# A change to a kernel

A Trainium2 kernel in raw Bass. Each change is traced through the code before it is run; then its result is given, and at the end why.

## The inputs

From the reference program:

~~~python
kernel_name = 'mk_xattn_ffn_d4_seqx_r8_3784f4'
~~~

The reference program's inputs, by name, type and shape:

~~~text
x: float32 [8, 256, 128]
ctx_1024: float32 [8, 512, 128]
fside_BxS2_0: float32 [8, 512]
mask_Bx1xSxS2_ik0: int32 [8, 1, 256, 512]
mask_BxS2_bf1: bool [8, 512]
L0_ffn_router_w: float32 [16, 128]
L0_ffn_router_b: float32 [16]
L0_ffn_w1: float32 [512, 128]
L0_ffn_b1: float32 [512]
L0_ffn_w2: float32 [128, 512]
L0_ffn_b2: float32 [128]
L1_xattn_Wv: float32 [128, 128]
L1_xattn_Wk: float32 [128, 128]
L1_xattn_Wq: float32 [128, 128]
L1_xattn_Wo: float32 [128, 128]
L1_xattn_bo: float32 [128]
L1_ffn_norm1_w: float32 [128]
L1_ffn_w1: float32 [512, 128]
L1_ffn_act_scale: float32 [1]
L1_ffn_act_bias: float32 [1]
L1_ffn_norm2_w: float32 [512]
L1_ffn_w2: float32 [128, 512]
L2_xattn_Wq: float32 [1024, 128]
L2_xattn_Wkv: float32 [2048, 128]
L2_xattn_Wout: float32 [128, 1024]
L2_xattn_b_out: float32 [128]
L2_ffn_wqkv: float32 [2, 128, 1536]
L2_ffn_q_scale: float32 [2, 64]
L2_ffn_k_scale: float32 [2, 64]
L2_ffn_wo: float32 [2, 512, 128]
L2_ffn_ln_g: float32 [2, 128]
L2_ffn_ln_b: float32 [2, 128]
L2_ffn_w1: float32 [2, 128, 682]
L2_ffn_b1: float32 [2, 682]
L2_ffn_w2: float32 [2, 341, 128]
L2_ffn_b2: float32 [2, 128]
L3_xattn_wq: float32 [128, 128]
L3_xattn_bq: float32 [128]
L3_xattn_wk: float32 [128, 128]
L3_xattn_bk: float32 [128]
L3_xattn_wv: float32 [128, 128]
L3_xattn_bv: float32 [128]
L3_xattn_wo: float32 [128, 128]
L3_xattn_bo: float32 [128]
L3_ffn_clip_x: float32 [1]
L3_ffn_clip_down: float32 [1]
L3_ffn_w_gate: float32 [352, 128]
L3_ffn_w_up: float32 [352, 128]
L3_ffn_w_down: float32 [128, 352]
~~~

## The kernel

This version passes the check below. Parts that the changes do not touch are left out, as marked.

~~~python
import numpy as np
import concourse.bass as bass
from concourse import mybir
from contextlib import ExitStack
F32 = mybir.dt.float32
BF16 = mybir.dt.bfloat16
I32 = mybir.dt.int32
U8 = mybir.dt.uint8
ACT = mybir.ActivationFunctionType
ALU = mybir.AluOpType
AX = mybir.AxisListType
P = 128
B = 8
D = 128
S = 256
KV = 512
TPB = S // P
CPB = KV // P
NT = B * TPB
PAIRS = B // 2
AHEAD = 2
HEADS = 16
# ... lines 23 to 26 left out
        self.sem = ctx.enter_context(nc.semaphore(name))
        self.before = 0
    def after(self, n):
        return self.sem, n + self.before
class Ring:
# ... lines 32 to 47 left out
    def empty(self, i, u, m):
        s, n = self.at(i, u, m)
        return self.drained[s].after(n + 1)
# ... lines 51 to 59 left out
class Machine:
    def __init__(self, nc, ctx, dram):
# ... lines 62 to 76 left out
        self.parts_split = sig("parts_split")
# ... lines 78 to 93 left out
        self.passed = sig("passed")
# ... lines 95 to 116 left out
        self.zeroed = sig("zeroed")
        self.h_moved = sig("h_moved")
        self.step = sig("step")
        self.act_step = sig("act_step")
        self.pool_step = sig("pool_step")
# ... lines 122 to 132 left out
def load_constants(m, ctx):
# ... lines 134 to 138 left out
    at = 0
# ... lines 140 to 144 left out
    with nc.Block() as block:
# ... lines 146 to 156 left out
        def _(pool):
            for s in m.signals:
                if s is not m.loaded:
                    pool.sem_inc(s.sem, 2)
    for s in m.signals:
        s.before += 32 if s is m.loaded else 2
class Norm:
    def __init__(self, m, ctx, tiles, tag, buffers=2, dummies=0):
        self.m, self.tiles = m, tiles
        self.st = sbuf(m, ctx, f"st_{tag}", [P, tiles, 6])
        self.mv = sbuf(m, ctx, f"mv_{tag}", [P, tiles, 2])
        self.ve = sbuf(m, ctx, f"ve_{tag}", [P, tiles])
# ... lines 169 to 178 stand in the diff
            dve.sem_inc(m.passed.sem, 1)
            for j in js:
# ... lines 181 to 187 stand in the diff
                                  ALU.subtract, ALU.mult).then_inc(m.normed.sem, 1)
    def pool(self, pool, b):
        m, half = self.m, self.tiles // 2
        for w in range(2):
            pool.wait_ge(*m.var_eps.after(2 * b + w + 1))
            pool.tensor_tensor(self.rs[:, w * half:w * half + half], self.ve[:, w * half:w * half + half],
                               m.consts["minus_half"][:, 0:half], ALU.pow).then_inc(m.row_rstd.sem, 1)
    def close(self, steps):
        m, t = self.m, self.tiles
        for s, n in ((m.row_stats, t), (m.row_moments, t), (m.var_eps, 2), (m.row_rstd, 2), (m.normed, t)):
            s.before += n * steps
def l0_cross_attention(m):
    nc, d, x, k = m.nc, m.dram, m.x, m.consts
    with ExitStack() as ctx:
        sb = lambda name, shape, dt=F32: sbuf(m, ctx, f"{name}_l0x", shape, dt)
        norm = Norm(m, ctx, NT, "l0x", buffers=1)
        ctxT = sb("ctxT", [P, (B + 1) * KV])
        rows = sb("rows", [P, (B + 1) * CPB, D])
        xnT = sb("xnT", [P, (B + 2) * S])
        xs = [sb(f"xs{u}", [P, S]) for u in range(2)]
        nmax, sums, inv = sb("nmax", [P, 2, TPB]), sb("sums", [P, 2, TPB]), sb("inv", [P, 2, TPB])
        probs = [sb(f"probs{j}", [P, KV]) for j in range(TPB)]
        pT = [sb(f"pT{j}", [P, CPB, P]) for j in range(TPB)]
        TURNS = NT // 4
        ring = Ring([psum(m, ctx, f"ring{n}_l0x", [P, 512]) for n in range(2)], m.filled, m.drained, 0, lead=TURNS)
        first = lambda f: (0, 0, f - ring.lead)
        s_ps = [psum(m, ctx, f"s_ps{j}_l0x", [P, KV]) for j in range(TPB)]
        t_ps = [psum(m, ctx, f"t_ps{j}_l0x", [P, KV]) for j in range(TPB)]
        y_ps = [psum(m, ctx, f"y_ps{u}_l0x", [P, TPB * D]) for u in range(2)]
        with nc.Block() as block:
            @block.sync
            def _(sp):
                for b in range(B + 1):
                    if b >= 2:
                        sp.wait_ge(*m.streamed[b % 2].after(32 * (b // 2)))
                    sp.dma_start(ctxT[:, b * KV:(b + 1) * KV], d["ctxT"][:, b * KV:(b + 1) * KV]).then_inc(m.streamed[b % 2].sem, 16)
                    sp.dma_start(rows[:, b * CPB:(b + 1) * CPB, :], d["ctx"][b * KV:(b + 1) * KV, :].rearrange("(c p) d -> p c d", p=P))\
# ... lines 225 to 228 left out
            def _(pool):
                pool.memset(xnT[:, B * S:], 0.0).then_inc(m.zeroed.sem, 1)
                norm.pool(pool, 0)
            @block.vector
            def _(dve):
                norm.vector(dve, 0, 0, lambda j: x[:, j, :])
# ... lines 235 to 239 left out
                with dve.Fori(0, PAIRS) as i:
                    for u in range(2):
# ... lines 242 to 250 left out
                        for j in range(TPB):
                            ins = dve.scalar_tensor_tensor(out=x[:, TPB * b + j, :], in0=y_ps[u][:, j * D:(j + 1) * D],
                                                           scalar=inv[:, u, j:j + 1], in1=x[:, TPB * b + j, :],
                                                           op0=ALU.mult, op1=ALU.add)
# ... lines 255 to 257 left out
            def _(act):
                turn_all(m, None, act, ring, first, None, xnT)
# ... lines 260 to 263 left out
                act.wait_ge(*m.zeroed.after(1))
                for f in range(TURNS):
                    act.wait_ge(*ring.empty(*first(f)))
                for b in range(2):
                    act.activation(xs[b][:], xnT[:, b * S:(b + 1) * S], ACT.Copy).then_inc(m.h_moved.sem, 1)
                for j in range(TPB):
                    exponential(0, 0, j)
                with act.Fori(0, PAIRS) as i:
                    for u in range(2):
                        b = 2 * i + u
                        act.activation(xs[u][:], xnT[:, bass.ds((b + 2) * S, S)], ACT.Copy).then_inc(m.h_moved.sem, 1)
# ... lines 275 to 312 left out
def turn_all(m, pe, act, ring, first, src, dst, at0=0):
    for f in range(NT // 4):
        at = first(at0 + f)
# ... lines 316 to 324 left out
def l0_block_ffn(m):
# ... lines 326 to 328 left out
    T, BT = B * S, 512
    STEPS, TS = T // BT, BT // P
    with ExitStack() as ctx:
        sb = lambda name, shape, dt=F32: sbuf(m, ctx, f"{name}_l0f", shape, dt)
        norm = Norm(m, ctx, NT, "l0f", buffers=1)
# ... lines 334 to 336 left out
        xnT = sb("xnT", [P, T])
# ... lines 338 to 343 left out
        TURNS = NT // 4
# ... lines 345 to 347 left out
        ring = Ring([psum(m, ctx, f"ring{n}_l0f", [P, BT]) for n in range(4)], m.filled, m.drained, HC // 2, lead=TURNS + 1)
        first = lambda f: (0, 0, f - ring.lead)
# ... lines 350 to 352 left out
        with nc.Block() as block:
            @block.sync
            def _(sp):
                for dst, src in ((router[:], d["L0_ffn_router_w"]), (router_b[:], d["L0_ffn_router_b"]), (w1[:], d["L0_ffn_w1"]),
                                 (b2[:], d["L0_ffn_b2"].rearrange("o (p n) -> (o p) n", n=1)),
                                 (w2[:], d["L0_ffn_w2"].rearrange("(c p) d -> p c d", p=P))):
                    sp.dma_start(dst, src).then_inc(m.loaded.sem, 16)
# ... lines 360 to 364 left out
            def _(pool):
                pool.memset(chosenT[:], 0.0).then_inc(m.zeroed.sem, 1)
                norm.pool(pool, 0)
            @block.vector
            def _(dve):
# ... lines 370 to 376 left out
                dve.wait_ge(*ring.empty(*at))
                dve.sem_inc(m.passed.sem, 1)
# ... lines 379 to 383 left out
                dve.sem_inc(m.passed.sem, 1)
# ... lines 385 to 388 left out
                for c in range(HC):
                    dve.wait_ge(*ring.empty(STEPS - 1, 0, HID + c))
                with dve.Fori(0, STEPS) as i:
                    for c in range(HC):
                        cols = hT[:, c, bass.ds(i * BT, BT)]
                        dve.wait_ge(*ring.full(i, 0, SPREAD + c))
                        dve.tensor_tensor(cols, ring.bank(0, SPREAD + c)[:], cols, ALU.mult).then_inc(ring.drains(0, SPREAD + c), 1)
                with dve.Fori(0, STEPS // 2) as i:
                    for u in range(2):
                        dve.wait_ge(*m.turned.after(2 * i + u + 1))
                        tiles = x[:, bass.ds(TS * (2 * i + u), TS), :]
# ... lines 400 to 403 left out
            def _(act):
# ... lines 405 to 411 left out
                act.wait_ge(*m.zeroed.after(1))
# ... lines 413 to 421 left out
            def _(pe):
# ... lines 423 to 426 left out
                for f in range(TURNS):
                    pe.wait_ge(*ring.empty(*first(f)))
                for j in range(NT):
                    out = ring.bank(*at[1:])[:, j * NB:(j + 1) * NB]
                    pe.matmul(out, k["ones"][0:1, :], router_b[:], start=True, stop=False)
                    ins = pe.matmul(out, xnT[:, j * P:(j + 1) * P], router[:], start=False, stop=True)
                ins.then_inc(ring.fills(*at[1:]), 1)
                with pe.Fori(0, STEPS) as i:
                    for c in range(HC):
                        pe.wait_ge(*ring.free(i, 0, HID + c))
                        pe.matmul(ring.bank(0, HID + c)[:], w1[:, c * P:(c + 1) * P], xnT[:, bass.ds(i * BT, BT)], start=True, stop=True)\
# ... lines 438 to 446 left out
                for w in range(2):
                    pe.wait_ge(*ring.empty(0, 0, CHOICE + w))
# ... lines 449 to 453 left out
                with pe.Fori(0, STEPS // 2) as i:
                    for u in range(2):
                        for c in range(HC):
                            pe.wait_ge(*ring.empty(2 * i + u, 0, SPREAD + c))
# ... lines 458 to 467 left out
        norm.close(1)
        ring.close(2 + STEPS * HC)
        for s, n in ((m.loaded, 16 * (5 + HC)), (m.step, 2 * NT + 2), (m.zeroed, 1), (m.mask_ready, 1), (m.pv_done, STEPS), (m.pv_copied, STEPS),
                     (m.turned, STEPS), (m.x_updated, STEPS)):
            s.before += n
def head_attention(m, tag, hd, wq, wk, wv, wo, bo, bq=None, bk=None, bv=None, mask=None, key_mask=None, key_bias=None):
    nc, d, x, k = m.nc, m.dram, m.x, m.consts
    small = hd == D // HEADS
    G = 4 if small else 2
    NG = HEADS // G
    W = P // G
    NK = 1 if small else NG
    VW = HEADS * W
# ... lines 481 to 486 left out
    TURNS = B * S // 512
# ... lines 488 to 490 left out
    Q = OUT + 1
    K = Q + (0 if small else HEADS * S // 512)
    V = K + (1 if small else 0)
    GROUP = V + VF
    PER = GROUP + NG
    after = {SUMS: 2, OUT: 14 if small else 9}
    after.update({SPREAD + n: 3 + DEEP + n for n in range(OUT - SPREAD)})
    after.update({K: 0} if small else {Q + n: 10 + n for n in range(V - Q)})
# ... lines 499 to 502 left out
    assert max(after[f] for f in range(Q, V)) < UNITS - DEEP and max(after[f] for f in range(GROUP)) < UNITS - 1
    with ExitStack() as ctx:
        norm = Norm(m, ctx, NT, tag, buffers=1)
# ... lines 506 to 508 left out
        wo_s = sb("wo", [P, NG, D])
        bo_s = sb("bo", [1, D])
        ctxT = [sb(f"ctxT{u}", [P, KV]) for u in range(2)]
        xnT = sb("xnT", [P, (B + 1) * S])
        q = [sb(f"q{u}", [P, HEADS, S], BF16 if small else F32) for u in range(2)]
        v = [sb(f"v{u}", [P, CPB, VW]) for u in range(2)]
        nmax = sb("nmax", [P, 2, UNITS])
        sums = sb("sums", [P, 2, TPB, HEADS])
        inv = sb("inv", [P, TPB * HEADS])
        inv_rest, nothing = sb("inv_rest", [P, TPB * HEADS]), sb("nothing", [P, TPB * HEADS])
        inv_parts = sb("inv_parts", [P, TPB, 3, HEADS], BF16)
        invT = sb("invT", [P, S], BF16)
# ... lines 521 to 527 stand in the diff
            q_all = sb("q_all", [P, (B + 1) * S])
            k_all = sb("k_all", [P, KV])
# ... lines 530 to 548 stand in the diff
            key_u8 = sb("key_u8", [P, (B + 1) * KV], U8)
            zeros += [key_u8[:, B * KV:]]
        if masked:
            mask_b = [sb(f"mask_b{u}", [P, TPB if mask is not None else 1, KV], BF16) for u in range(2)]
            minus_s = [sb(f"minus_s{n}", [P, KV]) for n in range(DEEP)]
        KBW = B * KV // P
# ... lines 555 to 568 stand in the diff
        T0 = 1 if small else 0
        s_ps = [psum(m, ctx, f"s_ps{n}_{tag}", [P, KV]) for n in range(DEEP)]
        t_ps = [psum(m, ctx, f"t_ps{n}_{tag}", [P, KV]) for n in range(2)]
        if not small:
            folds = s_ps + t_ps
            QUART = HEADS // 4
            folded_heads = lambda n: wqk[:, n // 2 * 2 * QUART + n % 2:n // 2 * 2 * QUART + 2 * QUART:2, :]
        turn = lambda i, u, f: (i, u, order.index(f))
        prepared = lambda f: first(0) if small and f == K else (0, 0, f - GROUP)
        last_turn = lambda i, u: (i - 1 + u, 1 - u)
        def bank_before(b_i, u, c):
            g = c // (G * TPB) - 2
            return turn(b_i, u, GROUP + g) if g >= 0 else turn(*last_turn(b_i, u), GROUP + NG + g)
        first = lambda f: (0, 0, f - ring.lead)
# ... lines 583 to 587 left out
        cols512 = lambda f: slice(512 * f, 512 * f + 512)
        with nc.Block() as block:
            @block.sync
            def _(sp):
                def stream(b, u):
                    sp.dma_start(ctxT[u][:], d["ctxT"][:, bass.ds(b * KV, KV)]).then_inc(m.streamed[u].sem, 16)
# ... lines 594 to 596 left out
                for dst, src in ((wk_s[:], wk), (wq_s[:], wq)):
                    sp.dma_start(dst, src.rearrange("(g p) n -> p g n", p=P)).then_inc(m.qk_loaded.sem, 16)
                for u in range(2):
                    stream(u, u)
                loads = [(wv_s[:], wv), (bo_s[:], bo)]
                if key_bias is not None:
                    loads.append((kb[:], key_bias.rearrange("o (p n) -> (o p) n", p=P)))
                if not small:
                    loads.append((wo_s[:], wo.rearrange("(g p) n -> p g n", p=P)))
                if bq is not None:
                    loads += [(bq_s[:], bq.rearrange("o (p n) -> (o p) n", n=1)),
                              (bk_s[:], bk.rearrange("o (p n) -> (o p) n", n=1))]
                if key_mask is not None:
                    loads.append((key_u8[:, 0:B * KV], key_mask[0].partition_broadcast(P)))
                for dst, src in loads:
# ... lines 612 to 618 stand in the diff
                    n += G
                if bv is not None:
                    for h in range(G):
                        sp.dma_start(bv_s[W * h:W * h + hd, :], bv[hd * h:hd * (h + 1), :])\
                            .then_inc(m.loaded.sem, 16)
                    n += G
                assert n == NLOAD
                if key_bias is not None:
                    sp.wait_ge(*m.parts_ready.after(1))
                    for r in range(3):
                        sp.dma_start(bias_rows[r:r + 1, 0:B * KV], kb_part[:, r, :]).then_inc(m.rows_moved.sem, 16)
                    sp.wait_ge(*m.rows_moved.after(48))
                def stack(i, u):
                    b = 2 * i + u + 1
                    sp.wait_ge(*m.parts_split.after(2 * b + 1))
                    for w in range(2):
# ... lines 635 to 640 stand in the diff
                            sp.dma_start(q[1 - u][64 * w + row:64 * w + row + hd, w:HEADS:2, :],
                                         parts[64 * w:64 * w + 64, of_q, KV:KV + S]).then_inc(m.stacked[1 - u].sem, 16)
                        if key_bias is not None:
                            sp.dma_start(kT[1 - u][64 * w + BIAS:64 * w + BIAS + 3, :, :],
# ... lines 645 to 650 stand in the diff
                    for u in range(2):
                        if small:
                            sp.wait_ge(*ring.full(*turn(i, u, GROUP)))
                        else:
                            sp.wait_ge(*m.scores_ready.after(UNITS * (2 * i + u + 1)))
                        stream(2 * i + u + AHEAD, u)
                        if small:
                            stack(i, u)
                for u in range(2):
                    sp.wait_ge(*m.streamed[u].after(per_load * (PAIRS + 1)))
                    if small:
# ... lines 662 to 695 stand in the diff
                    pool.wait_ge(*m.sums_inverted.after(b + 1))
                    pool.tensor_tensor(part(0), heads(inv), heads(nothing), ALU.add).then_inc(m.inv_step.sem, 1)
                    pool.wait_ge(*m.inv_step.after(3 * b + 1))
                    pool.tensor_tensor(heads(inv_rest), heads(inv), part(0), ALU.subtract).then_inc(m.inv_step.sem, 1)
                    pool.wait_ge(*m.inv_step.after(3 * b + 2))
                    pool.tensor_tensor(part(1), heads(inv_rest), heads(nothing), ALU.add).then_inc(m.inv_step.sem, 1)
# ... lines 702 to 708 stand in the diff
                    pool.wait_ge(*m.zeroed.after(NFIRST + len(later_zeros) + n))
                    pool.sem_inc(m.passed.sem, 1)
                    pool.memset(t, 1.0).then_inc(m.zeroed.sem, 1)
                pool.wait_ge(*m.zeroed.after(NFIRST + NLATER))
                pool.sem_inc(m.passed.sem, 1)
                pool.wait_ge(*m.ready_made.after(1))
                pool.sem_inc(m.passed.sem, 1)
                with pool.Fori(0, PAIRS) as i:
# ... lines 717 to 730 stand in the diff
                    dve.wait_ge(*m.turned.after(1))
                    dve.tensor_copy(bo_s[:], t_ps[0][0:1, 0:D]).then_inc(m.step.sem, 1)
                    done += 1
                if bq is not None:
                    dve.tensor_scalar(bq_s[:], bq_s[:], hd ** -0.5, None, ALU.mult).then_inc(m.step.sem, 1)
                    done += 1
                if key_bias is not None:
                    for r in range(2):
                        dve.tensor_copy(kb_part[:, r, :], kb[:]).then_inc(m.step.sem, 1)
                        dve.wait_ge(*m.step.after(done + 1))
                        dve.tensor_tensor(kb[:], kb[:], kb_part[:, r, :], ALU.subtract).then_inc(m.step.sem, 1)
                        dve.wait_ge(*m.step.after(done + 2))
                        done += 2
                    dve.tensor_copy(kb_part[:, 2, :], kb[:]).then_inc(m.step.sem, 1)
                    done += 1
                dve.wait_ge(*m.step.after(done))
# ... lines 747 to 752 stand in the diff
                        if f == SPREAD:
                            dve.wait_ge(*ring.empty(*turn(*last_turn(i, u), PER - 1)))
                        dve.wait_ge(*ring.full(*at))
                        g = 2 * (f - SPREAD)
                        og = o[1 - u][:, g:g + 2, :].rearrange("p g t -> p (g t)")
                        dve.tensor_tensor(og, ring.bank(*at[1:])[:], og, ALU.mult).then_inc(ring.drains(*at[1:]), 1)
                    if f == OUT:
                        dve.wait_ge(*ring.full(*at))
                        rows = m.x_padded[:, bass.ds(TPB * (2 * i + u), TPB), :]
                        dve.tensor_tensor(rows, ring.bank(*at[1:])[:, 0:TPB * D].rearrange("p (t d) -> p t d", d=D), rows, ALU.add)\
                            .then_inc(ring.drains(*at[1:]), 1)
                    if V <= f < GROUP:
# ... lines 765 to 768 left out
                        else:
                            c, half = divmod(f - V, VW // 512)
                            dve.tensor_copy(v[1 - u][:, c, cols512(half)], ring.bank(*at[1:])[:]).then_inc(ring.drains(*at[1:]), 1)
                def convert_mask(i, u):
# ... lines 773 to 776 left out
                    else:
                        of = key_u8[:, bass.ds(b * KV, KV)].unsqueeze(1)
# ... lines 779 to 785 left out
                for f in range(V, GROUP):
                    drain(-1, 1, f, prepared(f))
                with dve.Fori(0, PAIRS) as i:
                    for u in range(2):
                        b = 2 * i + u
                        invert_sums(b, u)
                        for n in range(UNITS + DEEP):
# ... lines 793 to 798 left out
                            if n < UNITS:
                                dve.wait_ge(*m.scores_ready.after(UNITS * b + n + 1))
                                if masked:
                                    if n == 0:
                                        dve.wait_ge(*m.mask_ready.after(b + 1))
                                    dve.sem_inc(m.passed.sem, 1)
                                    dve.tensor_tensor_reduce(out=minus_s[n % DEEP][:], in0=s_ps[n % DEEP][:],
                                                             in1=mask_b[u][:, n % TPB if mask is not None else 0, :], scale=-1.0,
                                                             scalar=3e38, op0=ALU.add, op1=ALU.min,
# ... lines 808 to 811 left out
                            if DEEP <= n:
                                for f in due[n - DEEP]:
                                    drain(i, u, f, turn(i, u, f))
# ... lines 815 to 820 left out
            def _(act):
                def drain(i, u, f, at):
# ... lines 823 to 825 left out
                    if f == SUMS:
                        act.wait_ge(*ring.full(*at))
                        act.activation(invT[0:3 * HEADS, :], ring.bank(*at[1:])[0:3 * HEADS, 0:S], ACT.Copy).then_inc(ring.drains(*at[1:]), 1)
                    if Q <= f < K:
# ... lines 830 to 833 left out
                    if K <= f < V:
                        act.wait_ge(*ring.full(*at))
                        to = k_all[:]
# ... lines 837 to 840 left out
                if small:
                    act.wait_ge(*m.loaded.after(16 * NLOAD))
                    drain(-1, 1, K, prepared(K))
# ... lines 844 to 848 left out
                for f in range(TURNS):
                    at = first(T0 + f)
                    act.wait_ge(*ring.full(*at))
                    act.activation(xnT[:, cols512(f)], ring.bank(*at[1:])[:], ACT.Copy).then_inc(ring.drains(*at[1:]), 1)
                if small:
                    act.wait_ge(*m.ready_made.after(1))
                    for f in range(TURNS):
# ... lines 856 to 860 left out
                        else:
                            act.activation(q_all[:, cols512(f)], ring.bank(*at[1:])[:], ACT.Identity, bias=bq_s[:, 0:1],
                                           scale=hd ** -0.5).then_inc(ring.drains(*at[1:]), 1)
                for f in range(V if small else Q, GROUP):
                    drain(-1, 1, f, prepared(f))
                with act.Fori(0, PAIRS) as i:
                    for u in range(2):
                        b = 2 * i + u
                        for n in range(UNITS + DEEP):
# ... lines 870 to 881 left out
                            if DEEP <= n:
                                for f in due[n - DEEP]:
                                    drain(i, u, f, turn(i, u, f))
                        for f in due[UNITS]:
                            drain(i, u, f, turn(i, u, f))
# ... lines 887 to 889 left out
            def _(pe):
# ... lines 891 to 896 left out
                def fill(i, u, f, at):
# ... lines 898 to 905 left out
                    elif f < OUT:
                        if f == SPREAD:
                            pe.wait_ge(*ring.empty(at[0], at[1], at[2] + (order.index(SUMS) - order.index(SPREAD) if i is not PAIRS else -1)))
# ... lines 909 to 913 left out
                    elif f == OUT:
                        pe.wait_ge(*ring.free(*at))
                        pe.wait_ge(*ring.empty(at[0], at[1], at[2] + (order.index(OUT - 1) - order.index(OUT) if i is not PAIRS else -1)))
# ... lines 917 to 939 left out
                    else:
# ... lines 941 to 946 left out
                        else:
                            c, half = divmod(f - V, VW // 512)
# ... lines 949 to 975 left out
                for f in range(TURNS if small else 0):
                    at = first(T0 + TURNS + f)
                    pe.wait_ge(*ring.empty(*first(T0 + f)))
# ... lines 979 to 984 left out
                for f in range(max(0, TURNS - RING), TURNS):
                    pe.wait_ge(*ring.empty(*first(T0 + f)))
                for f in range(V if small else Q, GROUP):
                    fill(-1, 1, f, prepared(f))
                for f in range(max(V, GROUP - RING), GROUP):
                    pe.wait_ge(*ring.empty(*prepared(f)))
                for n in range(DEEP):
                    scores(0, 0, n)
                with pe.Fori(0, PAIRS) as i:
                    for u in range(2):
                        b = 2 * i + u
                        for n in range(UNITS):
# ... lines 997 to 1004 left out
                            else:
                                if n + DEEP == UNITS:
                                    for f in range(max(Q, V - RING), V):
                                        pe.wait_ge(*ring.empty(*turn(i, u, f)))
# ... lines 1009 to 1011 left out
                        for f in range(max(V, GROUP - 4), GROUP):
                            pe.wait_ge(*ring.empty(*turn(i, u, f)))
# ... lines 1014 to 1037 left out
def l3_cross_attention(m):
    d = m.dram
    head_attention(m, "l3x", 8, d["L3_xattn_wq"], d["L3_xattn_wk"], d["L3_xattn_wv"], d["L3_xattn_wo"], d["L3_xattn_bo"],
                   bq=d["L3_xattn_bq"], bk=d["L3_xattn_bk"], bv=d["L3_xattn_bv"], key_bias=d["time_bias"])
def l1_bit_ffn(m):
# ... lines 1043 to 1046 left out
    TS = NT // STEPS
    EPS_NORM, EPS_Q, QMAX = 1e-8, 1e-5, 127.0
    with ExitStack() as ctx:
        sb = lambda name, shape, dt=F32: sbuf(m, ctx, f"{name}_l1f", shape, dt)
        norm = Norm(m, ctx, NT, "l1f", buffers=1)
# ... lines 1052 to 1057 left out
        small = lambda name: [sb(f"{name}{s}", [P, NT]) for s in range(2)]
# ... lines 1059 to 1075 left out
        with nc.Block() as block:
            @block.sync
            def _(sp):
                for dst, src in ((w[:, 0, :], d["L1_ffn_w1"]),
# ... lines 1080 to 1084 left out
                    sp.dma_start(dst, src).then_inc(m.loaded.sem, 16)
                sp.wait_ge(*m.loaded.after(96))
            @block.gpsimd
            def _(pool):
# ... lines 1089 to 1091 left out
                with pool.Fori(0, STEPS) as i:
                    rows = bass.ds(TS * i, TS)
                    pool.wait_ge(*m.squares_ready.after(i + 2))
                    pool.sem_inc(m.passed.sem, 1)
                    pool.tensor_tensor(rr[1][:, rows], ms[1][:, rows], k["minus_half"][:, 0:TS], ALU.pow).then_inc(m.powers_ready.sem, 1)
            @block.vector
            def _(dve):
                norm.vector(dve, 0, 0, lambda j: x[:, j, :])
                dve.wait_ge(*m.loaded.after(96))
                dve.tensor_reduce(wsum[:], w[:], AX.X, ALU.add, apply_absolute_value=True).then_inc(m.ready_made.sem, 1)
# ... lines 1102 to 1106 left out
                for n in range(2):
                    dve.tensor_scalar(w[:, n, :], w[:, n, :], wscale[:, n:n + 1], MAGIC, ALU.mult, ALU.add).then_inc(m.step.sem, 1)
                dve.wait_ge(*m.step.after(4))
                dve.tensor_scalar(w[:], w[:], MAGIC, 1.0, ALU.subtract, ALU.min).then_inc(m.step.sem, 1)
# ... lines 1111 to 1135 left out
                def round_rows(s, at, tiles, tile, r, dst, rows):
                    for j in range(tiles):
                        row = r[:, tile(j), :]
                        dve.tensor_scalar(row, row, qs[s][:, tile(j)], MAGIC, ALU.mult, ALU.add).then_inc(m.step.sem, 1)
                    dve.wait_ge(*m.step.after(at + tiles))
                    dve.tensor_scalar(dst[:, rows, :], r[:, rows, :], MAGIC, QMAX, ALU.subtract, ALU.min).then_inc(m.x_quantised.sem, 1)
# ... lines 1142 to 1160 left out
            def _(act):
# ... lines 1162 to 1169 left out
                def square_hidden(i):
                    act.wait_ge(*m.scales_ready.after(1))
                    for j in range(TS):
                        act.wait_ge(*m.scores_ready.after(TS * i + j + 1))
                        act.sem_inc(m.passed.sem, 1)
                        act.activation(h[:, bass.ds(TS * i + j, 1), :].rearrange("p t n -> p (t n)"), h_ps[j][:], ACT.Relu,
                                       scale=cc[0][:, bass.ds(TS * i + j, 1)]).then_inc(m.act_step.sem, 1)
                    rows = h[:, bass.ds(TS * i, TS), :]
                    act.wait_ge(*m.act_step.after(TS * (i + 1)))
                    act.sem_inc(m.passed.sem, 1)
                    act.activation(rows, rows, ACT.Square).then_inc(m.h_squared.sem, 1)
                    act.wait_ge(*m.h_squared.after(i + 1))
                    act.sem_inc(m.passed.sem, 1)
                    act.activation(rows, rows, ACT.Identity, scale=gain[:, 0:1], bias=offset[:, 0:1]).then_inc(m.squared_affine.sem, 1)
                    act.wait_ge(*m.squared_affine.after(i + 1))
                    act.sem_inc(m.passed.sem, 1)
# ... lines 1186 to 1239 left out
def shift_tokens(m, pe, dve, act, ring, first, hb):
    x, k = m.x, m.consts
    half, tiles = D // 2, NT // 2
    if dve is not None:
        dve.tensor_copy(hb[:, :, 0:half], x[:, :, 0:half]).then_inc(m.unshifted.sem, 1)
    for w in range(2):
        at = first(w)
# ... lines 1247 to 1255 left out
def local_attention(m, layer):
    nc, d, x, k = m.nc, m.dram, m.x, m.consts
    NH, HD = 8, 64
    INNER = NH * HD
    NG = NH // 2
# ... lines 1261 to 1264 left out
    TURN = QK + 2 * TPB
    V = TURN + 2 * TPB
# ... lines 1267 to 1269 left out
    GROUP = OUT + 1
    PER = GROUP + NG
    after = {QK: 0, QK + 1: 0, QK + 2: 1, QK + 3: 2, SUMS: 2, TURN: 2, TURN + 1: 3, TURN + 2: 3, TURN + 3: 4, SPREAD: 5,
             SPREAD + 1: 5, V: 6, V + 1: 6, OUT: 7}
# ... lines 1274 to 1276 left out
    SHIFTS, TURNS = 2, NT // 4
    AHEAD_OF_LOOP = [(0, f) for f in range(SUMS)] + [(1, f) for f in range(QK, TURN)]
    CHAIN = 3 * TPB
    with ExitStack() as ctx:
# ... lines 1281 to 1294 left out
        kT = [sb(f"kT{u}", [P, NG, S]) for u in range(2)]
# ... lines 1296 to 1298 left out
        inv, inv_rest, nothing = [sb(n, [P, TPB * NH]) for n in ("inv", "inv_rest", "nothing")]
        inv_parts = sb("inv_parts", [P, TPB, 3, HEADS], BF16)
        invT = sb("invT", [P, S], BF16)
# ... lines 1302 to 1305 left out
        ring = Ring([psum(m, ctx, f"ring{n}_l2a{layer}", [P, 512]) for n in range(RING)], m.filled, m.drained, PER,
                    lead=SHIFTS + TURNS + len(AHEAD_OF_LOOP))
        s_ps = [psum(m, ctx, f"s_ps{n}_l2a{layer}", [P, 512]) for n in range(DEEP)]
        t_ps = [psum(m, ctx, f"t_ps{n}_l2a{layer}", [P, 512]) for n in range(2)]
        first = lambda f: (0, 0, f - ring.lead)
        prepared = lambda b, f: first(SHIFTS + TURNS + AHEAD_OF_LOOP.index((b, f)))
        turn = lambda i, u, f: (i, u, order.index(f))
# ... lines 1313 to 1315 left out
        with nc.Block() as block:
# ... lines 1317 to 1325 left out
            def _(pool):
                zeros = [hT[:, B * S:], o[1][:], nothing[:], inv_parts[:], invT[:]] + [t[:] for t in q]
# ... lines 1328 to 1367 left out
            def _(dve):
# ... lines 1369 to 1439 left out
                with dve.Fori(0, PAIRS) as i:
                    for u in range(2):
                        b = 2 * i + u
                        at = lambda f: turn(i, u, f)
                        for n in range(NH + DEEP):
# ... lines 1445 to 1451 left out
                            if n < NH:
                                dve.wait_ge(*m.scores_ready.after(NH * b + n + 1))
                                dve.sem_inc(m.passed.sem, 1)
                                for j, cols in enumerate(TILES):
                                    dve.tensor_tensor_reduce(out=minus_s[n % DEEP][:, cols], in0=s_ps[n % DEEP][:, cols], in1=k["band"][:, cols],
                                                             scale=-1.0, scalar=3e38, op0=ALU.add, op1=ALU.min,
# ... lines 1458 to 1477 left out
            def _(act):
# ... lines 1479 to 1483 left out
                def drain(i, u, f, at):
# ... lines 1485 to 1489 left out
                    if TURN <= f < V and (f - TURN) % 2 == 0:
                        cols = slice((f - TURN) // 2 * P, ((f - TURN) // 2 + 1) * P)
# ... lines 1492 to 1649 left out
def gelu_ffn(m, layer):
# ... lines 1651 to 1654 left out
    T, BT = B * S, 512
    NB, TB = T // BT, BT // P
    with ExitStack() as ctx:
        sb = lambda name, shape, dt=F32: sbuf(m, ctx, f"{name}_l2f{layer}", shape, dt)
        norm = Norm(m, ctx, NT, f"l2f{layer}", buffers=1)
# ... lines 1660 to 1670 left out
        SHIFTS, TURNS = 2, NT // 4
        ring = Ring([psum(m, ctx, f"ring{n}_l2f{layer}", [P, BT]) for n in range(2 * NC)], m.filled, m.drained, NC,
                    lead=SHIFTS + TURNS)
        y_ps = [psum(m, ctx, f"y_ps{u}_l2f{layer}", [P, BT]) for u in range(2)]
        yT_ps = ring.banks[0:2]
        first = lambda f: (0, 0, f - ring.lead)
        assert PAIRS == NB
        with nc.Block() as block:
# ... lines 1679 to 1696 left out
            def _(dve):
# ... lines 1698 to 1710 left out
                with dve.Fori(0, NB // 2) as i:
                    for u in range(2):
                        n = 2 * i + u
                        dve.wait_ge(*m.turned.after(n + 1))
                        tiles = x[:, bass.ds(TB * n, TB), :]
# ... lines 1716 to 1719 left out
            def _(act):
                shift_tokens(m, None, None, act, ring, first, hb)
                act.wait_ge(*m.loaded.after(16 * NLOAD))
                for f in range(TURNS):
                    at = first(SHIFTS + f)
                    act.wait_ge(*ring.full(*at))
                    act.activation(hT[:, f * BT:(f + 1) * BT], ring.bank(*at[1:])[:], ACT.Identity, bias=lb[:, 0:1],
                                   scale=lg[:, 0:1]).then_inc(ring.drains(*at[1:]), 1)
# ... lines 1728 to 1774 left out
def l2_local_transformer(m):
    nc, x = m.nc, m.x
    with ExitStack() as ctx:
        norm = Norm(m, ctx, NT, "l2t", buffers=1, dummies=TPB)
# ... lines 1779 to 1802 left out
def l3_quantised_ffn(m):
    nc, d, x, k = m.nc, m.dram, m.x, m.consts
    I = 352
# ... lines 1806 to 1808 left out
    T = B * S
    BT = 512
    NB, TB = T // BT, BT // P
    with ExitStack() as ctx:
        sb = lambda name, shape, dt=F32: sbuf(m, ctx, f"{name}_l3f", shape, dt)
        norm = Norm(m, ctx, NT, "l3f", buffers=1)
# ... lines 1815 to 1822 left out
        top, peak, scale = sb("top", [P, 2]), sb("peak", [1, 2]), sb("scale", [P, 2])
# ... lines 1824 to 1832 left out
        with nc.Block() as block:
# ... lines 1834 to 1848 left out
            def _(dve):
# ... lines 1850 to 1916 left out
                with dve.Fori(0, NB // 2) as i:
                    for u in range(2):
# ... lines 1919 to 1923 left out
                        tiles = x[:, bass.ds(TB * n, TB), :]
# ... lines 1925 to 1954 left out
            def _(pe):
# ... lines 1956 to 1980 left out
                with pe.Fori(0, NB) as n:
                    for c, r in enumerate(ROWS):
                        if c == 0:
                            pe.wait_ge(*m.hidden_ready.after(NC * n))
                        cols = bass.ds(n * BT, BT)
# ... lines 1986 to 2026 left out
def shape_constants():
# ... lines 2028 to 2044 left out
    half = np.arange(0, 64, 2, dtype=f)
# ... lines 2046 to 2051 left out
    scale = (base[None, :] ** power[:, None]).astype(f)
    scale = np.concatenate([scale, scale], -1)
# ... lines 2054 to 2106 left out
~~~

## The check

Each version is built for the chip and then run in the instruction-level simulator with its race detector on. The run must end, and the outputs must be finite and agree with the reference within bounds. A version can fail by a data race, a semaphore race, a deadlock, NaN or inf, wrong values, a read of memory that it has not written, or a refusal by the build. The simulator fills memory that was never written with NaN and refuses most reads of bytes that still belong to an earlier tile.

## Change 1, to the kernel above

~~~diff
--- before.py
+++ after.py
@@ -169,10 +169,13 @@
         self.rs = sbuf(m, ctx, f"rs_{tag}", [P, tiles])
         self.padded = [sbuf(m, ctx, f"xn{u}_{tag}", [P, dummies + tiles, D]) for u in range(buffers)]
         self.xn = [t[:, dummies:, :] for t in self.padded]
+        self.halves = [range(w * tiles // 2, (w + 1) * tiles // 2) for w in range(2)]
     def vector(self, dve, b, u, src):
+        self.moments(dve, b, src)
+        self.scale(dve, b, u, src)
+    def moments(self, dve, b, src):
         m, half = self.m, self.tiles // 2
-        halves = [range(w * half, w * half + half) for w in range(2)]
-        for w, js in enumerate(halves):
+        for w, js in enumerate(self.halves):
             for j in js:
                 dve.bn_stats(self.st[:, j, :], src(j)).then_inc(m.row_stats.sem, 1)
             dve.wait_ge(*m.row_stats.after(half * (2 * b + w + 1)))
@@ -181,7 +184,9 @@
                 dve.bn_aggr(self.mv[:, j, :], self.st[:, j, :]).then_inc(m.row_moments.sem, 1)
             dve.wait_ge(*m.row_moments.after(half * (2 * b + w + 1)))
             dve.tensor_scalar(self.ve[:, js.start:js.stop], self.mv[:, js.start:js.stop, 1], LN_EPS, None, ALU.add).then_inc(m.var_eps.sem, 1)
-        for w, js in enumerate(halves):
+    def scale(self, dve, b, u, src):
+        m = self.m
+        for w, js in enumerate(self.halves):
             dve.wait_ge(*m.row_rstd.after(2 * b + w + 1))
             for j in js:
                 dve.tensor_scalar(self.xn[u][:, j, :], src(j), self.mv[:, j, 0:1], self.rs[:, j:j + 1],
@@ -521,7 +526,7 @@
         probs = [sb(f"probs{n}", [P, KV]) for n in range(DEEP)]
         pT = [sb(f"pT{n}", [P, G, CPB, S]) for n in range(2)]
         o = [sb(f"o{u}", [P, NG, S]) for u in range(2)]
-        first_zeros, later_zeros, zeros = [], [], [o[1][:], xnT[:, B * S:], nothing[:], invT[:]]
+        padded, first_zeros, later_zeros, zeros = [], [], [], [o[1][:], xnT[:, B * S:], nothing[:], invT[:]]
         if small:
             PAIR = HEADS // 2
             kT = [sb(f"kT{u}", [P, PAIR, KV], BF16) for u in range(2)]
@@ -530,19 +535,18 @@
             rest = sb("rest", [P, KV + S])
             parts = sb("parts", [P, 3, KV + S], BF16)
             zero = sb("zero", [P, KV])
-            first_zeros += [wo_s[:], zero[:], kT[0][:]]
-            later_zeros += [kT[1][:]]
-            zeros += [q_all[:, B * S:]] + [t[:] for t in v]
+            padded += [wo_s[:]]
+            first_zeros += [kT[0][:], zero[:], q[0][:]]
+            later_zeros += [kT[1][:], q[1][:]]
+            zeros += [q_all[:, B * S:]]
             STACK = [(0, 0, 0), (8, 0, 1), (16, 1, 0), (24, 1, 1), (48, 0, 2), (56, 2, 0)]
             BIAS = 32
             NSTACK = 4 * len(STACK) + 2 * (key_bias is not None)
-            first_zeros += [q[0][:]]
-            later_zeros += [q[1][:]]
         else:
             wqk = sb("wqk", [P, HEADS, D])
         if bq is not None:
             bq_s, bk_s, bv_s = sb("bq", [P, 1]), sb("bk", [P, 1]), sb("bv", [P, NG])
-            first_zeros = [bv_s[:]] + first_zeros
+            padded += [bv_s[:]]
         if mask is not None:
             mask_i = [sb(f"mask_i{u}", [P, TPB, KV], I32) for u in range(2)]
         if key_mask is not None:
@@ -555,14 +559,15 @@
         if key_bias is not None:
             kb, kb_part = sb("kb", [P, KBW]), sb("kb_part", [P, 3, KBW], BF16)
             bias_rows = sb("bias_rows", [3, (B + 1) * KV], BF16)
-            zeros += [bias_rows[:]]
+            zeros += [bias_rows[:, B * KV:]]
         NLOAD = 2 + (G if small else 1) + (2 + G) * (bq is not None) + (key_mask is not None) + (key_bias is not None)
         NZERO = len(zeros) + 1
         if key_bias is not None:
             ones_of = [[t[64 * w + BIAS:64 * w + BIAS + 3, w:HEADS:2, :] for w in range(2)] for t in q]
         else:
             ones_of = [[], []]
-        NFIRST, NLATER = len(first_zeros) + len(ones_of[0]), len(later_zeros) + len(ones_of[1])
+        NPADDED, NK0 = len(padded), len(padded) + 2
+        NFIRST, NLATER = len(padded) + len(first_zeros) + len(ones_of[0]), len(later_zeros) + len(ones_of[1])
         NSTEP = NZERO + 2 * (bq is not None) + 5 * (key_bias is not None)
         ring = Ring([psum(m, ctx, f"ring{n}_{tag}", [P, 512]) for n in range(RING)], m.filled, m.drained, PER,
                     lead=TURNS + (TURNS if small else 0) + GROUP - Q)
@@ -612,7 +617,7 @@
                     sp.dma_start(dst, src).then_inc(m.loaded.sem, 16)
                 n = len(loads)
                 if small:
-                    sp.wait_ge(*m.zeroed.after(NFIRST))
+                    sp.wait_ge(*m.zeroed.after(NPADDED))
                     for h in range(G):
                         sp.dma_start(wo_s[W * h:W * h + hd, :, :], wo.rearrange("(g h e) n -> h e g n", h=G, e=hd)[h])\
                             .then_inc(m.loaded.sem, 16)
@@ -635,6 +640,8 @@
                         for row, _, of_k in STACK:
                             sp.dma_start(kT[1 - u][64 * w + row:64 * w + row + hd, :, :], parts[64 * w:64 * w + 64, of_k, 0:KV])\
                                 .then_inc(m.stacked[1 - u].sem, 16)
+                    if isinstance(i, int):
+                        sp.wait_ge(*m.zeroed.after(NFIRST))
                     sp.wait_ge(*m.parts_split.after(2 * b + 2))
                     for w in range(2):
                         for row, of_q, _ in STACK:
@@ -645,6 +652,7 @@
                                          bias_rows[:, bass.ds(b * KV, KV)].unsqueeze(1).to_broadcast([3, PAIR, KV]))\
                                 .then_inc(m.stacked[1 - u].sem, 16)
                 if small:
+                    sp.wait_ge(*m.zeroed.after(NK0))
                     stack(-1, 1)
                     sp.wait_ge(*m.zeroed.after(NFIRST + NLATER))
                 with sp.Fori(0, PAIRS) as i:
@@ -662,34 +670,23 @@
                         sp.wait_ge(*m.stacked[u].after(16 * NSTACK * (PAIRS + 1 - u)))
             @block.gpsimd
             def _(pool):
-                for t in first_zeros:
+                for t in padded + first_zeros[:1]:
                     pool.memset(t, 0.0).then_inc(m.zeroed.sem, 1)
-                for n, t in enumerate(ones_of[0]):
-                    pool.wait_ge(*m.zeroed.after(len(first_zeros) + n))
+                norm.pool(pool, 0)
+                def split(i, u, side):
+                    b = 2 * i + u + 1
+                    src, cols = ((k_all[:], slice(0, KV)), (q_all[:, bass.ds(b * S, S)], slice(KV, KV + S)))[side]
+                    at = 6 * b + 3 * side
+                    nothing = zero[:, 0:cols.stop - cols.start]
+                    pool.tensor_tensor(parts[:, 0, cols], src, nothing, ALU.add).then_inc(m.pool_step.sem, 1)
+                    pool.wait_ge(*m.pool_step.after(at + 1))
                     pool.sem_inc(m.passed.sem, 1)
-                    pool.memset(t, 1.0).then_inc(m.zeroed.sem, 1)
-                pool.wait_ge(*m.zeroed.after(NFIRST))
-                pool.sem_inc(m.passed.sem, 1)
-                norm.pool(pool, 0)
-                def split(i, u, at_k):
-                    b = 2 * i + u + 1
-                    pool.wait_ge(*ring.empty(*at_k))
-                    sides = ((k_all[:], slice(0, KV)), (q_all[:, bass.ds(b * S, S)], slice(KV, KV + S)))
-                    for side, (src, cols) in enumerate(sides):
-                        at = 6 * b + 3 * side
-                        nothing = zero[:, 0:cols.stop - cols.start]
-                        pool.tensor_tensor(parts[:, 0, cols], src, nothing, ALU.add).then_inc(m.pool_step.sem, 1)
-                        pool.wait_ge(*m.pool_step.after(at + 1))
-                        pool.sem_inc(m.passed.sem, 1)
-                        pool.tensor_tensor(rest[:, cols], src, parts[:, 0, cols], ALU.subtract).then_inc(m.pool_step.sem, 1)
-                        pool.wait_ge(*m.pool_step.after(at + 2))
-                        pool.tensor_tensor(parts[:, 1, cols], rest[:, cols], nothing, ALU.add).then_inc(m.pool_step.sem, 1)
-                        pool.wait_ge(*m.pool_step.after(at + 3))
-                        pool.tensor_tensor(parts[:, 2, cols], rest[:, cols], parts[:, 1, cols], ALU.subtract)\
-                            .then_inc(m.parts_split.sem, 1)
-                        if isinstance(i, int) and side == 0:
-                            pool.wait_ge(*ring.empty(*first(T0 + 2 * TURNS - 2)))
-                            pool.wait_ge(*ring.empty(*first(T0 + 2 * TURNS - 1)))
+                    pool.tensor_tensor(rest[:, cols], src, parts[:, 0, cols], ALU.subtract).then_inc(m.pool_step.sem, 1)
+                    pool.wait_ge(*m.pool_step.after(at + 2))
+                    pool.tensor_tensor(parts[:, 1, cols], rest[:, cols], nothing, ALU.add).then_inc(m.pool_step.sem, 1)
+                    pool.wait_ge(*m.pool_step.after(at + 3))
+                    pool.tensor_tensor(parts[:, 2, cols], rest[:, cols], parts[:, 1, cols], ALU.subtract)\
+                        .then_inc(m.parts_split.sem, 1)
                 def split_inv(b):
                     part = lambda r: inv_parts[:, :, r, :]
                     heads = lambda t: t[:].rearrange("p (t h) -> p t h", h=HEADS)
@@ -702,7 +699,18 @@
                     pool.wait_ge(*m.inv_step.after(3 * b + 3))
                     pool.tensor_tensor(part(2), heads(inv_rest), part(1), ALU.subtract).then_inc(m.inv_split.sem, 1)
                 if small:
-                    split(-1, 1, prepared(K))
+                    pool.memset(first_zeros[1], 0.0).then_inc(m.zeroed.sem, 1)
+                    pool.wait_ge(*m.zeroed.after(NK0))
+                    pool.wait_ge(*ring.empty(*prepared(K)))
+                    split(-1, 1, 0)
+                    pool.memset(first_zeros[2], 0.0).then_inc(m.zeroed.sem, 1)
+                    for n, t in enumerate(ones_of[0]):
+                        pool.wait_ge(*m.zeroed.after(NK0 + 1 + n))
+                        pool.sem_inc(m.passed.sem, 1)
+                        pool.memset(t, 1.0).then_inc(m.zeroed.sem, 1)
+                    for f in range(TURNS - 2, TURNS):
+                        pool.wait_ge(*ring.empty(*first(T0 + TURNS + f)))
+                    split(-1, 1, 1)
                 for t in later_zeros:
                     pool.memset(t, 0.0).then_inc(m.zeroed.sem, 1)
                 for n, t in enumerate(ones_of[1]):
@@ -717,14 +725,17 @@
                     for u in range(2):
                         split_inv(2 * i + u)
                         if small:
-                            split(i, u, turn(i, u, K))
+                            pool.wait_ge(*ring.empty(*turn(i, u, K)))
+                            for side in range(2):
+                                split(i, u, side)
                 split_inv(B)
             @block.vector
             def _(dve):
-                norm.vector(dve, 0, 0, lambda j: x[:, j, :])
+                norm.moments(dve, 0, lambda j: x[:, j, :])
                 for t in zeros:
                     dve.memset(t, 0.0).then_inc(m.step.sem, 1)
                 dve.memset(sums[:, 1], 1.0).then_inc(m.step.sem, 1)
+                norm.scale(dve, 0, 0, lambda j: x[:, j, :])
                 done = NZERO
                 dve.wait_ge(*m.loaded.after(16 * NLOAD))
                 if bv is not None:
@@ -747,6 +758,9 @@
                 if key_bias is not None:
                     dve.engine_nop().then_inc(m.parts_ready.sem, 1)
                 dve.engine_nop().then_inc(m.ready_made.sem, 1)
+                if small:
+                    for t in v:
+                        dve.memset(t[:], 0.0)
                 assert done == NSTEP
                 def drain(i, u, f, at):
                     if SPREAD <= f < OUT:
~~~

### Trace

1. Hunks in order.
 - Norm: `vector` is split into `moments` and `scale`; `self.halves` is new. It touches row_stats, row_moments, var_eps, row_rstd and normed.
 - Lists: `padded` holds wo_s and bv_s; `first_zeros` becomes kT[0], zero, q[0]; both `v` tiles leave `zeros`.
 - `zeros` takes only `bias_rows[:, B * KV:]`; NPADDED and NK0 are new.
 - sync: the waits on `zeroed` become NPADDED, then NK0, then NFIRST inside `stack`.
 - gpsimd: the memsets are spread out, `norm.pool` moves earlier, and `split` handles one side per call.
 - vector: the zeros go between `moments` and `scale`; the `v` memsets come after `ready_made` and carry no increment.

2. Norm. With 16 tiles, `range(w * tiles // 2, (w + 1) * tiles // 2)` gives 0..7 and 8..15, as before. For b = 0 the waits in `moments` are row_stats 8 and 16 and row_moments 8 and 16. `half` is still assigned in `moments`; `scale` does not use it. Does `scale` read mv or rs too early? The mv writes were met by the row_moments waits, and rs by `dve.wait_ge(*m.row_rstd.after(2 * b + w + 1))`. The callers of `vector` get the same sequence.

3. `zeroed` counts in the small call (hd 8, with bq and key_bias). padded = [wo_s, bv_s], so NPADDED = 2 and NK0 = 4. Pool writes wo_s (1), bv_s (2), kT[0] (3), then `norm.pool`, then zero (4), then q[0] (5), two ones memsets (6, 7), then kT[1], q[1] (8, 9) and two ones (10, 11). NFIRST = 2 + 3 + 2 = 7 and NLATER = 2 + 2 = 4, the old totals. The ones waits are `NK0 + 1 + n` = 5, 6; the later ones are `NFIRST + len(later_zeros) + n` = 9, 10. All agree with the positions.

4. Can sync pass `NPADDED` on a wrong memset, since kT[0]'s also increments? All increments come from Pool. By the Trainium skill's GPSIMD page an instruction completes only when all eight cores are done, and each core takes its shares one after the other, so the count reaches 2 only after wo_s and bv_s. The wo_s and bv_s DMAs that follow write just those two tiles.

5. `zero` is now written after `norm.pool`. Its readers in `split` come after `pool.wait_ge(*m.zeroed.after(NK0))`, value 4, so cross-core or pipelined reading is covered. k_all is covered by `ring.empty(*prepared(K))`. Inside the loop, `pool.wait_ge(*ring.empty(*turn(i, u, K)))` moved out of `split` but still stands before both sides.

6. `split` arithmetic. For i = -1, u = 1: b = 0, side 0 uses pool_step 1..3 and side 1 has at = 3, so 4..6. For b = 1 the base is 6; for i = 3, u = 1, b = 8, the base is 48. Each side gives one parts_split, so `2 * b + 1` and `2 * b + 2` hold. The two waits before the prepared q side were on `first(T0 + 2 * TURNS - 2)` and `- 1`; the new loop f = 2, 3 with TURNS 4 names the same entries. The local `nothing` lives only inside `split`; `split_inv` still takes the outer tile.

7. `stack(-1, 1)` writes kT[0] and q[0]. kT[0] is cleared at count 3, below NK0 = 4. q[0] and its ones end at 7, and `sp.wait_ge(*m.zeroed.after(NFIRST))` stands before the q DMAs. The bias DMA into kT[0] comes later still. Inside the loop i is not an int, so that wait is skipped; the one for `NFIRST + NLATER` = 11 before the loop covers kT[1] and q[1]. Matmul readers that follow the stacked DMAs therefore follow the clearing too.

8. Could the new order deadlock? Pool needs var_eps, which DVE raises in `moments` with no wait on Pool. DVE `scale` needs row_rstd, raised after three independent memsets. Sync waits parts_ready, which DVE gives after `scale`, the loads and `m.step.after(done)`; the loads need only NPADDED, raised at Pool's start. Pool then waits for the K drain, for which ACT needs the loads, not parts_split. The q drains need ready_made from DVE. No printed edge returns to sync's `stack`. PE's prologue waits at 949–975 are partly left out.

9. bias_rows. Three DMAs fill `[r:r + 1, 0:B * KV]`, met by `rows_moved.after(48)`. Block b = 8 reads the tail, cleared by DVE and completed through `m.step.after(done)` before parts_ready. The two parts are disjoint and together cover the row. NZERO is taken after the last append, so removing `v` lowers zeros, done and NSTEP together.

10. The `v` memsets have no increment and follow ready_made. Who relied on ready_made for `v`? The printed drain for V entries writes `v[1 - u]` on DVE; the small branch at 765–768 is left out, but it sits inside DVE's `drain`. The prelude drains into v[0] and turn (0, 0) into v[1], both later in the same DVE stream.

11. Is the memset ordered against the copy over it, and against PE? The skill says the VectorE queue is strict FIFO and that the next op does not start until the pipe empties; its warning that this drain fails concerns a read after a write. This pair is write after write, and the drain of a V entry reads PSUM, not `v`. PE reads `v` after `ring.empty(*prepared(f))`, raised by the later DVE copy, whose completion follows the memsets. The printed l0 code likewise collects several `ins = dve.scalar_tensor_tensor(...)` results in one name. How the detector treats same-engine write after write without a wait is not stated, so this remains the open risk.

12. Remaining places. `nothing` and the q_all tail are read by Pool after ready_made. bv_s is loaded after NPADDED and read by PE after `loaded`. In a non-small call without bq, the padded and zero lists of Pool are empty, `first_zeros[:1]` is empty, and the indexed accesses stand under `if small`. No tile grows.

13. Weighing: no count, address or cycle fails in the printed lines. The riskiest access is the unsignalled memset of `v`, closed by DVE's in-order stream and the drained increment of the copy that PE awaits. The forecast is a pass, with a data race on `v` as the main alternative.

Verdict before the run: it passes the check (chance of passing: 77 in 100).

### Result

The version failed with a data race.

~~~text
RaceCondition: Single-core race (core 0)
WRITE(v0_l1x) without proper synchronization with prior op WRITE(v0_l1x) which is DVE instruction #274, but this WRITE is only synchronized with DVE instructions through #273.
Prior Instruction I-1588 : DVE Memset out=[dt.float32@v0_l1x_set:[[2048, 128], [1, 2048]]] mode=Const constant=0 
Current Instruction I-1593 : DVE TensorCopy wait:S[bank1_filled]>=19 out=[dt.float32@v0_l1x_set:[[2048, 128], [32, 64], [1, 8]]] in=[dt.float32@ring1_l1x_set:[[512, 128], [1, 512]]]  update:S[bank1_drained]++1
~~~

## Trying a fix

Step 11 names this open risk: `v0_l1x`'s memset (#274) carries no increment, so the V drain's copy, I-1593, waits only for `bank1_filled` and is synchronized through #273. A repair needs a counted completion for both memsets and a DVE wait before any drain; `m.step` already serves that purpose.

~~~diff
--- before.py
+++ after.py
@@ -569,5 +569,5 @@
         NPADDED, NK0 = len(padded), len(padded) + 2
         NFIRST, NLATER = len(padded) + len(first_zeros) + len(ones_of[0]), len(later_zeros) + len(ones_of[1])
-        NSTEP = NZERO + 2 * (bq is not None) + 5 * (key_bias is not None)
+        NSTEP = NZERO + 2 * (bq is not None) + 5 * (key_bias is not None) + (len(v) if small else 0)
         ring = Ring([psum(m, ctx, f"ring{n}_{tag}", [P, 512]) for n in range(RING)], m.filled, m.drained, PER,
                     lead=TURNS + (TURNS if small else 0) + GROUP - Q)
@@ -761,5 +761,7 @@
                 if small:
                     for t in v:
-                        dve.memset(t[:], 0.0)
+                        dve.memset(t[:], 0.0).then_inc(m.step.sem, 1)
+                    done += len(v)
+                    dve.wait_ge(*m.step.after(done))
                 assert done == NSTEP
                 def drain(i, u, f, at):
~~~

The wait counts both memsets, so every later copy into either `v` tile is ordered after its clearing, and PE follows through the drained counts. `ready_made` still goes first. `NSTEP` and `done` grow by 2 together; the left-out close likely adds `NSTEP`, otherwise a later layer miscounts `m.step`. A hidden fault in the reordered `zeroed` waits is the other risk, since the race stopped the run early. A pass is the more likely outcome. Chance of passing: 83 in 100.

The patched version failed with a data race.

~~~text
RaceCondition: Serialization hazard (Pool instruction with Q7 core 0 writing SBUF partitions 96-111 then Pool instruction with Q7 core 6 writing SBUF partitions 96-111): the earlier instruction is Pool instruction #459 and engine Pool is only synchronized with Pool instructions through #458 when the current instruction issues; two Q7 cores both reading, or both writing, the same 16 SBUF partitions at the same time can corrupt data and hang the Pool engine (seen on trn2 hardware). Make the Pool engine wait for the earlier instruction's completion before it issues the current one.
Earlier instruction:
I-11399 :  PL Memset out=[dt.bfloat16@q0_l3x_set+393472:[[4096, 3], [512, 8], [1, 256]]] mode=Const constant=16256  update:S[zeroed]++1
Current instruction:
[cut]
~~~

### A second try, on top of the first

The first fault is gone: the run reached `l3x`, and a second fault that it hid now shows. The earlier instruction, Pool #459, is the `1.0` memset of `ones_of[0]` with w = 1: offset 393472 is 96 * 4096 + 256, so core 0 writes from partition 96. It raises `zeroed` to 7; the ones waits end at `NK0 + 1 + n` = 6, and Pool is synchronized through #458. The current instruction is cut; it is likely the first `tensor_tensor` of `split(-1, 1, 1)`, where core 6 writes `parts` on partitions 96-111. The change deleted Pool's `NFIRST` wait, and its `ring.empty` waits count only the q drains. Pool must wait for 7 there; the later group keeps its `NFIRST + NLATER` wait.

~~~diff
--- before.py
+++ after.py
@@ -709,4 +709,6 @@
                         pool.sem_inc(m.passed.sem, 1)
                         pool.memset(t, 1.0).then_inc(m.zeroed.sem, 1)
+                    pool.wait_ge(*m.zeroed.after(NFIRST))
+                    pool.sem_inc(m.passed.sem, 1)
                     for f in range(TURNS - 2, TURNS):
                         pool.wait_ge(*ring.empty(*first(T0 + TURNS + f)))
~~~

With the wait at 7, the last ones memset has completed before Pool issues any full-height instruction, so no two cores share partitions 96-111. The seven increments all come from earlier Pool instructions, so no cycle arises, and in the call without ones the wait counts the memsets already issued. The remaining risk is a further ordering fault in `l3x` after this point, such as the `bias_rows` halves or sync's staged waits; both look sound as printed. Chance of passing: 86 in 100.

The patched version passed the check.

The pass confirms that the `v` clearing and the last ones memset are now ordered; the patched version was not run on a chip. The patch cures both faults. It gives up DVE running into the drains and Pool into the q side before those memsets end. The added `pool.sem_inc(m.passed.sem, 1)` was not tested alone. "Any full-height instruction" is false: `pool.memset(first_zeros[2], 0.0)` comes before the wait; it holds for later ones.

## Why change 1 failed

For `v`, the first message gives the rule: two DVE writes to the same bytes need a wait on the first one's completion or an explicit drain between them, and queue order does not count. In the passing kernel `v` stood in `zeros`, where each memset had `.then_inc(m.step.sem, 1)` and the wait on `done` covered it.

For Pool, the second message gives the rule: two Q7 cores may not both read, or both write, the same 16 partitions at once. Cores count from the operand's start partition, and the Trainium skill's GPSIMD page says consecutive Pool instructions are no barrier between cores. The old `pool.wait_ge(*m.zeroed.after(NFIRST))` stood before `norm.pool` and `split`, and protected both.

The Pool hazard is real on trn2. Whether a chip would be harmed by the `v` pair is unclear: the measured stale data on the skill's VectorE page concerns reads after writes, and the second `v` memset stands between the pair.

The trace in hindsight. Step 11 went wrong. It put the right question about the right pair, then leaned on "strict FIFO" and "the next op does not start until the pipe empties", and left only the detector's rule open. The Trainium skill's VectorE page adds that an op that is not held starts earlier, and calls the drain no data-visibility fence. The measured warning does concern reads after writes, but taking a write after a write to be safe for that reason was an assumption, as was step 13's "closed by DVE's in-order stream".

The comparison with l0 was empty: those instructions write different slices `x[:, TPB * b + j, :]`. The copy's increment orders PE after the copy, not the copy after the memset.

The removed lines showed the answer: `[t[:] for t in v]` left a list whose memsets each increment `step` before a wait, and step 10 saw that no increment replaced it.

Step 3 counted the call with `key_bias`, where the second fault lay. It listed the ones waits as 5 and 6 and the last ones memset as 7, and checked that positions agreed, but did not ask which Pool wait still covered 7 before `split(-1, 1, 1)`. Step 7 found 7 covered for sync alone. Step 5 asked about cores for readers of `zero` and not for two writes to the same partitions.

To carry over. When a memset moves past the wait that used to cover it, or that wait is removed, check that a wait on its completion, through its own increment or that of a later compute instruction of the same engine, or, for an access by the same engine, an explicit drain, still precedes the next read or write of the same bytes, even on the same VectorE queue. On Pool, check the same before the next instruction in which another Q7 core writes the same 16 partitions, whatever the tile.
